# Hybrid transformer block: layer norm, causal attention, mixture of experts, state-space layer

A Trainium2 kernel in raw Bass, and a series of changes to it. Each change is traced through the code, then its result is given.

The attention part runs 8 head pairs over 2 batches as 32 slots, `h = 4 * p + kk`, each of 12 score chunks. In a slot the Tensor engine forms scores for head `h` and outputs for head `h - 1`, the Scalar engine takes exponentials into `probs`, the Pool masks diagonal blocks, and the Vector engine takes row maxima and scales outputs. The even slots but the last also project the next unit's queries and keys through the two `misc` banks and split them into a high part and a low part (`qs`, `ks`, `k2`). Counting semaphores such as `hi_done`, `k_low`, `masked` and `out_used` order the engines, each wait naming a count computed from the slot, unit and chunk.

## The inputs

The reference program's inputs, by name, type and shape:

~~~text
L0_attn_a_x: float32 [2, 1024, 128]
L0_attn_a_W_qk: float32 [128, 2048]
L0_attn_a_W_out: float32 [1024, 128]
L0_attn_b_W_in: float32 [128, 512]
L0_attn_b_b_in: float32 [512]
L0_attn_b_conv_w: float32 [256, 3]
L0_attn_b_conv_b: float32 [256]
L0_attn_b_W_dt: float32 [256, 64]
L0_attn_b_b_dt: float32 [64]
L0_attn_b_W_B: float32 [256, 64]
L0_attn_b_b_B: float32 [64]
L0_attn_b_W_C: float32 [256, 64]
L0_attn_b_b_C: float32 [64]
L0_attn_b_W_si: float32 [64, 256]
L0_attn_b_b_si: float32 [256]
L0_attn_b_D: float32 [256]
L0_attn_b_W_out: float32 [256, 128]
L0_attn_b_b_out: float32 [128]
L0_ffn_gate_w: float32 [128, 16]
L0_ffn_gate_b: float32 [16]
L0_ffn_shared_wg: float32 [128, 64]
L0_ffn_shared_wu: float32 [128, 64]
L0_ffn_shared_wd: float32 [64, 128]
L0_ffn_experts_wg: float32 [16, 128, 64]
L0_ffn_experts_wu: float32 [16, 128, 64]
L0_ffn_experts_wd: float32 [16, 64, 128]
~~~

## The kernel

This version passes the check below. Parts that the changes do not touch are left out, as marked.

~~~python
from contextlib import ExitStack
import concourse.bass as bass
from concourse import mybir
FP32 = mybir.dt.float32
F32R = mybir.dt.float32r
BF16 = mybir.dt.bfloat16
I32 = mybir.dt.int32
ALU = mybir.AluOpType
ACT = mybir.ActivationFunctionType
AX = mybir.AxisListType
P = 128
BATCH, SEQ, D = 2, 1024, 128
TOKENS = BATCH * SEQ
TILES = TOKENS // P
BANK = 512
GROUPS = TOKENS // BANK
PER = BANK // P
EPS = 1e-5
HEADS, DH = 16, 64
PAIRS = HEADS // 2
QT = SEQ // P
BETA = DH ** -0.5
MASKED = -3.0e38
EXPERTS, INTER = 16, 64
STEPS = EXPERTS // 2 + 1
INNER, STATE, TAPS = 256, 64, 3
def wait(eng, sem, value):
    if not isinstance(value, int) or value > 0:
        eng.wait_ge(sem, value)
def bcast(ap, n):
    return ap.unsqueeze(2).to_broadcast([ap.shape[0], ap.shape[1], n])
class Scope:
# ... lines 33 to 39 left out
    def sb(self, name, shape, dt=FP32):
        return self.stack.enter_context(self.nc.sbuf_tensor(f"{self.tag}_{name}", shape, dt))
    def ps(self, name, n=1):
        banks = [self.stack.enter_context(self.nc.psum_tensor(f"{self.tag}_{name}{i}", [P, BANK], FP32))
                 for i in range(n)]
        return banks if n > 1 else banks[0]
    def sem(self, name):
        return self.stack.enter_context(self.nc.semaphore(f"{self.tag}_{name}"))
def layernorm_transposed(nc, tag, k, residual=None, load=None):
    with Scope(nc, tag) as s:
        tp = s.ps("tp", GROUPS)
# ... lines 51 to 65 left out
        with nc.Block() as block:
            if load:
                @block.sync
                def _(sp):
                    load(sp, x_loaded)
            @block.vector
            def _(dve):
                for n in range(GROUPS):
                    if load:
                        dve.wait_ge(x_loaded[n], 16)
                    dve.reduce_sum(cols(tot, n), grp(k.x, n), AX.X).then_inc(summed, 1)
                dve.wait_ge(summed, GROUPS)
                dve.tensor_scalar(mean[:, :], tot[:, :], 1.0 / D, None, ALU.mult).then_inc(meaned, 1)
                dve.wait_ge(meaned, 1)
                for n in range(GROUPS):
                    dve.tensor_tensor(grp(k.xn, n), grp(k.x, n), bcast(cols(mean, n), D),
                                      ALU.subtract).then_inc(centred, 1)
                for n in range(GROUPS):
                    dve.wait_ge(squared, n + 1)
                    dve.reduce_sum(cols(tot, n), grp(sq, n), AX.X).then_inc(summed, 1)
                dve.wait_ge(summed, 2 * GROUPS)
                dve.tensor_scalar(var[:, :], tot[:, :], 1.0 / D, EPS, ALU.mult, ALU.add).then_inc(varied, 1)
                dve.wait_ge(rooted, 1)
                dve.reciprocal(rstd[:, :], sd[:, :]).then_inc(inverted, 1)
                dve.wait_ge(inverted, 1)
                for n in range(GROUPS):
                    dve.tensor_tensor(grp(k.xn, n), grp(k.xn, n), bcast(cols(rstd, n), D),
                                      ALU.mult).then_inc(normed, 1)
                for n in range(GROUPS):
                    dve.wait_ge(high, n + 1)
                    c = slice(n * BANK, (n + 1) * BANK)
                    dve.tensor_tensor(k.xlo[:, c], tp[n][:, :], k.xhi[:, c].bitcast(FP32),
                                      ALU.subtract).then_inc(low, 1)
                if residual is not None:
                    dve.wait_ge(normed, GROUPS)
                    dve.tensor_tensor(residual[:, :, :], k.x[:, :, :], k.xn[:, :, :], ALU.add)
            @block.scalar
            def _(act):
                for n in range(GROUPS):
                    act.wait_ge(centred, n + 1)
                    act.activation(grp(sq, n), grp(k.xn, n), ACT.Square).then_inc(squared, 1)
                act.wait_ge(varied, 1)
                act.activation(sd[:, :], var[:, :], ACT.Sqrt).then_inc(rooted, 1)
                for n in range(GROUPS):
                    act.wait_ge(transposed, n + 1)
                    act.activation(k.xhi[:, n * BANK:(n + 1) * BANK], tp[n][:, :], ACT.Copy).then_inc(high, 1)
            @block.tensor
            def _(pe):
                for n in range(GROUPS):
                    pe.wait_ge(normed, n + 1)
                    for j in range(PER):
                        last = pe.transpose(tp[n][:, j * P:(j + 1) * P], k.xn[:, n * PER + j, :], k.ident[:, :])
                    last.then_inc(transposed, 1)
HALF = QT // 2
SCORE_CHUNKS = [(j, j, HALF) for j in range(HALF)] + [(j, max(j, HALF), QT) for j in range(QT)]
NCHUNK = len(SCORE_CHUNKS)
CHUNK_AT = [P * sum(b - a for _, a, b in SCORE_CHUNKS[:c]) for c in range(NCHUNK + 1)]
DIAGONAL = [c for c, (j, a, _) in enumerate(SCORE_CHUNKS) if a == j]
FIRST_HALF_STEPS = HALF
MAX_CHUNKS = [(i, 0, i + 1) for i in range(HALF)]
for _i in range(HALF, QT):
    MAX_CHUNKS += [(_i, 0, HALF), (_i, HALF, _i + 1)]
NMAX = len(MAX_CHUNKS)
MAX_PER_STEP = [1, 1, 1, 1, 1, 2, 2, 2, 1, 0, 0, 0]
MAX_FIRST = [sum(MAX_PER_STEP[:c]) for c in range(NCHUNK)]
PROJ_STEPS = [0, 2, 4, 6]
KNAT_STEPS = [2, 5]
MROW_STEP = 9
PROLOGUE_FILLS = 7
BODY_FILLS = [5, 3, 5, 3]
def attention(nc, k, w_qk):
    with Scope(nc, "at") as s:
# ... lines 138 to 160 left out
        scores_ready, exp_done, masked = s.sem("scores_ready"), s.sem("exp_done"), s.sem("masked")
        av_done, ln_done = s.sem("av_done"), s.sem("ln_done")
        inv_done, out_used = s.sem("inv_done"), s.sem("out_used")
        wq_view = w_qk.rearrange("d (a c) -> d a c", a=2)
        def rows(l):
            return slice(DH * l, DH * l + DH)
        def fill_no(slot, i):
            return i if slot < 0 else PROLOGUE_FILLS + sum(BODY_FILLS[:slot]) + i
        def bank_of(slot, i):
            return fill_no(slot, i) % 2
        def fills(p):
            def unit_proj(slot, unit):
                return [(slot, i, lo_done, 4 * unit + 2 * i + 2) for i in range(2)] + \
                    [(slot, i, hi_done, 8 * unit + 2 * i + 2) for i in (2, 3)]
            def unit_knat(slot, first, unit):
                return [(slot, first + i, knat_done, 2 * unit + i + 1) for i in range(2)]
            if p is None:
                return unit_proj(-1, 0) + unit_knat(-1, 4, 0) + [(-1, 6, mrow_done, 1)]
            found = unit_proj(0, 2 * p + 1) + [(0, 4, mrow_done, 4 * p + 2)]
            found += unit_knat(1, 0, 2 * p + 1) + [(1, 2, mrow_done, 4 * p + 3)]
            more = not is_last(p)
            found += (unit_proj(2, 2 * p + 2) if more else []) + [(2, 4, mrow_done, 4 * p + 4)]
            return found + (unit_knat(3, 0, 2 * p + 2) + [(3, 2, mrow_done, 4 * p + 5)] if more else [])
        def wait_fill_free(eng, p, slot, i):
            first = isinstance(p, int) and p == 0
            before = [] if slot < 0 else fills(None) if first else fills(p - 1)
# ... lines 187 to 194 left out
        def slots(emit, eng):
            for kk in range(4):
                emit(0, kk)
            with eng.Fori(1, PAIRS - 1) as p:
                for kk in range(4):
                    emit(p, kk)
            for kk in range(4):
                emit(PAIRS - 1, kk)
        def is_last(p, kk=3):
            return isinstance(p, int) and p == PAIRS - 1 and kk >= 3
        def next_unit(p, kk):
            return 2 * p + (1 if kk < 2 else 2)
        def no_prep(p, kk):
            return isinstance(p, int) and p == PAIRS - 1 and kk >= 2
        with nc.Block() as block:
            @block.sync
            def _(sp):
                def load_w(p):
                    wait(sp, w_split, 2 * p)
                    sp.dma_start(w_raw[:, :, :], wq_view[:, :, bass.ds(p * P, P)]).then_inc(w_loaded, 16)
                def duplicate(u, unit):
                    sp.wait_ge(hi_done, unit * 8 + 4)
                    for l in range(2):
                        sp.dma_start(q2[u][l][rows(l), :].bitcast(FP32),
                                     qs[u][l][rows(l), :].bitcast(FP32)).then_inc(dup_done, 16)
                    sp.wait_ge(hi_done, unit * 8 + 8)
                    for l in range(2):
                        sp.dma_start(ks[u][l][rows(1 - l), :].bitcast(FP32),
                                     ks[u][l][rows(l), :].bitcast(FP32)).then_inc(dup_done, 16)
                load_w(0)
                duplicate(0, 0)
                def body(p):
                    duplicate(1, 2 * p + 1)
                    if not is_last(p):
                        load_w(p + 1)
                        duplicate(0, 2 * p + 2)
                body(0)
                with sp.Fori(1, PAIRS - 1) as p:
                    body(p)
                body(PAIRS - 1)
                sp.wait_ge(dup_done, 64 * 2 * PAIRS)
            @block.gpsimd
            def _(pool):
                pool.memset(maskb[:, :], 0.0).then_inc(consts, 1)
                pool.memset(identb[:, :], 0.0).then_inc(consts, 1)
                pool.memset(neg_block[:, :, :], 0.0).then_inc(consts, 1)
                for u in range(2):
                    pool.memset(k_nat[u][:, :, 1, :], 1.0).then_inc(consts, 1)
                pool.wait_ge(consts, 5)
                pool.affine_select(out=maskb[:, :], in_=maskb[:, :], compare_op=ALU.is_ge, fill=MASKED,
                                   base=0, pattern=[[-1, P]], channel_multiplier=1).then_inc(consts, 1)
                pool.affine_select(out=identb[:, :], in_=identb[:, :], compare_op=ALU.not_equal, fill=1.0,
                                   base=0, pattern=[[-1, P]], channel_multiplier=1).then_inc(consts, 1)
                pool.affine_select(out=neg_block[:, :, :], in_=neg_block[:, :, :], compare_op=ALU.not_equal,
                                   fill=-1.0, base=0, pattern=[[-1, QT], [0, P]],
                                   channel_multiplier=1).then_inc(consts, 1)
                def split_w(p):
                    pool.wait_ge(w_loaded, 16 * (p + 1))
                    wait(pool, proj_ready, 8 * p)
                    pool.sem_inc(pool_turns, 1)
                    pool.tensor_copy(w_hi[:, :, :], w_raw[:, :, :]).then_inc(w_split, 1)
                    pool.wait_ge(w_split, 2 * p + 1)
                    pool.sem_inc(pool_turns, 1)
                    pool.tensor_tensor(w_lo[:, :, :], w_raw[:, :, :], w_hi[:, :, :].bitcast(FP32),
                                       ALU.subtract).then_inc(w_split, 1)
                def k_low_half(u, unit, i, before=None):
                    c = slice((i % 2) * BANK, (i % 2 + 1) * BANK)
                    pool.wait_ge(hi_done, 8 * unit + 2 * i + 2)
                    pool.sem_inc(pool_turns, 1)
                    pool.wait_ge(kt_done, 2 * unit + i - 1)
                    pool.sem_inc(pool_turns, 1)
                    for l in range(2):
                        if l == 1 or before is not None:
                            pool.wait_ge(*((k_low, 4 * unit + 2 * (i - 2) + 1) if l else before))
                            pool.sem_inc(pool_turns, 1)
                        pool.tensor_tensor(k2[u][l][rows(l), c], k_t[rows(l), c], ks[u][l][rows(l), c].bitcast(FP32),
                                           ALU.subtract).then_inc(k_low, 1)
                split_w(0)
                k_low_half(0, 0, 2, (w_split, 2))
                k_low_half(0, 0, 3, (k_low, 2))
                pool.wait_ge(k_low, 4)
                def slot(p, kk):
                    h = 4 * p + kk
                    if kk == 1 and not is_last(p):
                        split_w(p + 1)
                    prepare = kk % 2 == 0 and not no_prep(p, kk)
                    def between(i, before):
                        unit = next_unit(p, kk)
                        k_low_half((kk // 2 + 1) % 2, unit, i, before)
                        pool.wait_ge(k_low, 4 * unit + 2 * (i - 1))
                        pool.sem_inc(pool_turns, 1)
                    for c in DIAGONAL:
                        if prepare and c == NCHUNK - QT // 2:
                            between(2, (masked, len(DIAGONAL) * h + DIAGONAL.index(c)))
                        pool.wait_ge(exp_done, NCHUNK * h + c + 1)
                        pool.sem_inc(pool_turns, 1)
                        v = probs[:, CHUNK_AT[c]:CHUNK_AT[c] + P]
                        pool.affine_select(out=v, in_=v, compare_op=ALU.is_ge, fill=0.0, base=0,
                                           pattern=[[1, P]], channel_multiplier=-1).then_inc(masked, 1)
                    if prepare:
                        between(3, (masked, len(DIAGONAL) * (h + 1)))
                slots(slot, pool)
            @block.scalar
            def _(act):
                def proj_half(p, slot_no, u, unit, i):
                    bank = bank_of(slot_no, i)
                    act.wait_ge(proj_ready, 4 * unit + i + 1)
                    c = slice((i % 2) * BANK, (i % 2 + 1) * BANK)
                    if i >= 2:
                        if i == 2:
                            wait(act, k_low, 4 * unit)
                        act.activation(k_t[:, c], misc[bank][:, :], ACT.Copy).then_inc(kt_done, 1)
                    dst = qs if i < 2 else ks
                    for l in range(2):
                        act.activation(dst[u][l][rows(l), c], misc[bank][rows(l), :], ACT.Copy)\
                           .then_inc(hi_done, 1)
                def knat_half(p, slot_no, u, unit, i):
                    bank = bank_of(slot_no, i)
                    act.wait_ge(knat_ps_ready, 2 * unit + (i % 4) + 1)
                    act.activation(k_nat[u][:, HALF * (i % 4):HALF * (i % 4 + 1), 0::2, :],
                                   misc[bank][:, :].rearrange("p (t l d) -> p t l d", t=HALF, l=2),
                                   ACT.Copy).then_inc(knat_done, 1)
                def invert(g, l, half):
                    act.wait_ge(av_done, NCHUNK * g + (NCHUNK if half else FIRST_HALF_STEPS))
                    act.activation(inv[rows(l), half, :], out_ps[half][rows(1 - l), :], ACT.Ln).then_inc(ln_done, 1)
                    act.wait_ge(ln_done, 2 * g + half + 1)
                    act.activation(inv[rows(l), half, :], inv[rows(l), half, :], ACT.Exp, scale=-1.0)\
                       .then_inc(inv_done, 1)
                act.preload_act_table_set("natural_log_exp_and_others")
                for i in range(4):
                    proj_half(0, -1, 0, 0, i)
                for i in range(2):
                    bank = bank_of(-1, 4 + i)
                    act.wait_ge(knat_ps_ready, i + 1)
                    act.activation(k_nat[0][:, HALF * i:HALF * (i + 1), 0::2, :],
                                   misc[bank][:, :].rearrange("p (t l d) -> p t l d", t=HALF, l=2),
                                   ACT.Copy).then_inc(knat_done, 1)
                def slot(p, kk):
                    h = 4 * p + kk
                    zero = isinstance(p, int) and p == 0
                    for c in range(NCHUNK):
                        act.wait_ge(scores_ready, NCHUNK * h + c + 1)
                        if not (zero and kk == 0):
                            act.wait_ge(av_done, NCHUNK * (h - 1) + c + 1)
                        a, b = CHUNK_AT[c], CHUNK_AT[c + 1]
                        bank = (NCHUNK * kk + c) % 2
                        act.activation(probs[:, a:b], sc_ps[bank][:, 0:b - a], ACT.Exp, scale=BETA)\
                           .then_inc(exp_done, 1)
                        if c == 0 and not (zero and kk < 2):
                            invert(h - 2, kk % 2, 1)
                        if c == FIRST_HALF_STEPS and not (zero and kk == 0):
                            invert(h - 1, (kk + 1) % 2, 0)
                        if not no_prep(p, kk):
                            unit, u = next_unit(p, kk), (kk // 2 + 1) % 2
                            if kk % 2 == 0 and c - 1 in PROJ_STEPS:
                                proj_half(p, kk, u, unit, PROJ_STEPS.index(c - 1))
                            if kk % 2 == 1 and c - 1 in KNAT_STEPS:
                                knat_half(p, kk, u, unit, KNAT_STEPS.index(c - 1))
                slots(slot, act)
                invert(4 * PAIRS - 2, 0, 1)
                invert(4 * PAIRS - 1, 1, 0)
                invert(4 * PAIRS - 1, 1, 1)
            @block.vector
            def _(dve):
                for u in range(2):
                    for l in range(2):
                        o = DH * (1 - l)
                        dve.memset(q2[u][l][o:o + DH, :].bitcast(FP32), 0.0).then_inc(rows_set, 1)
                        dve.memset(k2[u][l][o:o + DH, :].bitcast(FP32), 0.0).then_inc(rows_set, 1)
                dve.wait_ge(rows_set, 8)
                for u in range(2):
                    for l in range(2):
                        o = DH * (1 - l)
                        dve.memset(k2[u][l][o:o + QT, :].bitcast(FP32), 1.0).then_inc(rows_set, 1)
                def low_half(p, slot_no, u, unit, i):
                    bank = bank_of(slot_no, i)
                    c = slice(i * BANK, (i + 1) * BANK)
                    for l in range(2):
                        dve.wait_ge(hi_done, 8 * unit + 2 * i + l + 1)
                        dve.tensor_tensor(qs[u][l][rows(1 - l), c], misc[bank][rows(l), :],
                                          qs[u][l][rows(l), c].bitcast(FP32), ALU.subtract).then_inc(lo_done, 1)
                def maxima(h, kk, c):
                    i, a, b = MAX_CHUNKS[c]
                    dst = row_max[:, kk % 2, i:i + 1] if i < HALF else half_max[:, kk % 2, i - HALF, (a > 0):(a > 0) + 1]
                    dve.wait_ge(max_ready, NMAX * h + c + 1)
                    dve.reduce_max(dst, max_ps[(NMAX * kk + c) % 2][:, 0:(b - a) * P], AX.X).then_inc(max_taken, 1)
                def join_maxima(h, kk):
                    dve.wait_ge(max_taken, NMAX * (h + 1))
                    dve.reduce_max(row_max[:, kk % 2, HALF:QT], half_max[:, kk % 2, :, :], AX.X)\
                       .then_inc(row_max_done, 1)
                def max_row(h, p, slot_no, i, u, l):
                    bank = bank_of(slot_no, i)
                    dve.wait_ge(row_max_t, h + 1)
                    o = DH * (1 - l)
                    mt = misc[bank][0:QT, 0:P].unsqueeze(1).to_broadcast([QT, QT, P])
                    dve.tensor_tensor(q2[u][l][o:o + QT, :].rearrange("r (i q) -> r i q", i=QT), mt,
                                      neg_block[:, :, :], ALU.mult)\
                       .then_inc(mrow_done, 1)
                def scale_out(g, p, kk, half):
                    l = kk % 2
                    dve.wait_ge(inv_done, 2 * g + half + 1)
                    at = p * (BATCH * SEQ) + (kk // 2) * SEQ + half * BANK
                    dve.tensor_tensor(k.attn_t[rows(l), bass.ds(at, BANK)], out_ps[half][rows(l), :],
                                      inv[rows(l), half, :], ALU.mult).then_inc(out_used, 1)
                for i in range(2):
                    low_half(0, -1, 0, 0, i)
                for c in range(NMAX):
                    maxima(0, 0, c)
                join_maxima(0, 0)
                dve.wait_ge(consts, 8)
                dve.wait_ge(rows_set, 12)
                max_row(0, 0, -1, 6, 0, 0)
                def slot(p, kk):
                    h = 4 * p + kk
                    zero = isinstance(p, int) and p == 0
                    nk = (kk + 1) % 4
                    for c in range(NCHUNK):
                        if not is_last(p, kk):
                            for m in range(MAX_FIRST[c], MAX_FIRST[c] + MAX_PER_STEP[c]):
                                maxima(h + 1, nk, m)
                        if c == 1 and not (zero and kk < 2):
                            scale_out(h - 2, p if kk >= 2 else p - 1, (kk + 2) % 4, 1)
                        if c == FIRST_HALF_STEPS + 1 and not (zero and kk == 0):
                            scale_out(h - 1, p if kk >= 1 else p - 1, (kk + 3) % 4, 0)
                        if kk % 2 == 0 and not no_prep(p, kk) and c - 2 in PROJ_STEPS[:2]:
                            low_half(p, kk, (kk // 2 + 1) % 2, next_unit(p, kk), PROJ_STEPS.index(c - 2))
                        if c == MROW_STEP - 1 and not is_last(p, kk):
                            join_maxima(h + 1, nk)
                    if not is_last(p, kk):
                        max_row(h + 1, p, kk, BODY_FILLS[kk] - 1, nk // 2, nk % 2)
                slots(slot, dve)
                last = PAIRS - 1
                scale_out(4 * PAIRS - 2, last, 2, 1)
                scale_out(4 * PAIRS - 1, last, 3, 0)
                scale_out(4 * PAIRS - 1, last, 3, 1)
            @block.tensor
            def _(pe):
                def project(p, slot_no, b, unit, i):
                    bank = wait_fill_free(pe, p, slot_no, i)
                    a = i // 2
                    c = slice(b * SEQ + (i % 2) * BANK, b * SEQ + (i % 2 + 1) * BANK)
# ... lines 436 to 439 left out
                def turn_k(p, slot_no, first, unit, i):
                    bank = wait_fill_free(pe, p, slot_no, first + i)
                    pe.wait_ge(kt_done, 2 * unit + i + 1)
                    for t in range(HALF):
                        j = HALF * i + t
# ... lines 445 to 447 left out
                def max_scores(h, kk, c):
                    i, a, b = MAX_CHUNKS[c]
                    u, l = kk // 2, kk % 2
                    n = (NMAX * kk + c) % 2
                    wait(pe, max_taken, NMAX * h + c - 1)
                    diag = b == i + 1
                    pe_last = pe.matmul(max_ps[n][:, 0:(b - a) * P], qs[u][l][:, i * P:(i + 1) * P],
                                        ks[u][l][:, a * P:b * P], start=True, stop=not diag)
                    if diag:
                        o = (i - a) * P
                        pe_last = pe.matmul(max_ps[n][:, o:o + P], identb[:, :], maskb[:, :], start=False, stop=True)
                    pe_last.then_inc(max_ready, 1)
                def wait_unit(unit):
                    pe.wait_ge(hi_done, 8 * (unit + 1))
                    pe.wait_ge(lo_done, 4 * (unit + 1))
                    pe.wait_ge(dup_done, 64 * (unit + 1))
                def turn_max(h, kk, p, slot_no, i):
                    bank = wait_fill_free(pe, p, slot_no, i)
                    pe.wait_ge(row_max_done, h + 1)
                    pe.transpose(misc[bank][0:QT, 0:P], row_max[:, kk % 2, :], k.ident[:, :])\
                      .then_inc(row_max_t, 1)
                def scores(h, kk, c):
                    j, a, b = SCORE_CHUNKS[c]
                    u, l = kk // 2, kk % 2
                    n = (NCHUNK * kk + c) % 2
                    if c == 0:
                        pe.wait_ge(mrow_done, h + 1)
                        if kk % 2 == 0:
                            pe.wait_ge(k_low, 2 * (h + 2))
                    wait(pe, exp_done, NCHUNK * h + c - 1)
                    o = sc_ps[n][:, 0:(b - a) * P]
                    pe.matmul(o, ks[u][l][:, j * P:(j + 1) * P], qs[u][l][:, a * P:b * P], start=True, stop=False)
                    pe.matmul(o, k2[u][l][:, j * P:(j + 1) * P], q2[u][l][:, a * P:b * P], start=False, stop=True)\
                      .then_inc(scores_ready, 1)
                def outputs(g, kk, c):
                    j, a, b = SCORE_CHUNKS[c]
                    u, l = kk // 2, kk % 2
                    half = int(c >= FIRST_HALF_STEPS)
                    if c == 0:
                        pe.wait_ge(masked, len(DIAGONAL) * (g + 1) - 2)
                    if c >= NCHUNK - 2:
                        pe.wait_ge(masked, len(DIAGONAL) * g + DIAGONAL.index(c) + 1)
                    if c in (0, FIRST_HALF_STEPS):
                        wait(pe, out_used, 2 * g + half - 1)
                    o = (a - half * HALF) * P
                    kn = k_nat[u][:, j, l:l + 2, :].rearrange("p l d -> p (l d)")
                    pe.matmul(out_ps[half][:, o:o + (b - a) * P], kn, probs[:, CHUNK_AT[c]:CHUNK_AT[c + 1]],
                              start=(j == 0), stop=(c in (FIRST_HALF_STEPS - 1, NCHUNK - 1)))\
                      .then_inc(av_done, 1)
                pe.wait_ge(w_split, 2)
                for i in range(4):
                    project(0, -1, 0, 0, i)
# ... lines 500 to 506 left out
                turn_max(0, 0, 0, -1, 6)
                def slot(p, kk):
                    h = 4 * p + kk
                    zero = isinstance(p, int) and p == 0
                    nk = (kk + 1) % 4
                    for c in range(NCHUNK):
                        if not (zero and kk == 0):
                            if c == 0 and kk % 2 == 1:
                                pe.wait_ge(knat_done, 2 * (2 * p + kk // 2 + 1))
                            outputs(h - 1, (kk + 3) % 4, c)
                        scores(h, kk, c)
                        if not is_last(p, kk):
                            if c == 0 and kk % 2 == 1:
                                wait_unit(next_unit(p, kk))
                            for m in range(MAX_FIRST[c], MAX_FIRST[c] + MAX_PER_STEP[c]):
                                max_scores(h + 1, nk, m)
                        if not no_prep(p, kk):
                            unit = next_unit(p, kk)
                            if kk % 2 == 0 and c in PROJ_STEPS:
                                if kk == 2 and c == PROJ_STEPS[0]:
                                    pe.wait_ge(w_split, 2 * (p + 2))
                                project(p, kk, (kk // 2 + 1) % 2, unit, PROJ_STEPS.index(c))
                            if kk % 2 == 1 and c in KNAT_STEPS:
                                turn_k(p, kk, 0, unit, KNAT_STEPS.index(c))
                        if c == MROW_STEP and not is_last(p, kk):
                            turn_max(h + 1, nk, p, kk, BODY_FILLS[kk] - 1)
# ... lines 533 to 535 left out
RING = 2
BUFS = 3
LAST = STEPS - 1
NSTEPS = STEPS * GROUPS
PREPARE = dict(centre=-21, square=-19, variance=-18, root=-16, norm=-16, residual=-15, turn=-14, high=-13,
               low=-13, logits=-10, sigmoid=-9, natural=-7, route1=-7, route2=-6, route3=-5, turn_w=-3,
               w_high=-2, w_low=-3)
FINISH = dict(add_up=1, centre=2, square=4, variance=5, root=6, norm=6, turn=7, high=8, low=8)
SOURCE_TILES = [[-23, -22.8, -22.6, -22.4], [-20, -19, -18, -17], [-13, -10, -9, -6.5], [-6.4, -6.3, -6.2, -2.5]]
SOURCE_ADDED = [-22, -12.5, -4.5, -1.3]
ORDER = ["source", "add_up"] + list(PREPARE)
# ... lines 547 to 558 left out
class GroupNorm:
# ... lines 560 to 566 left out
    def centre(self, dve, n, x):
        dve.reduce_sum(self.tot[:, :], x, AX.X).then_inc(self.small, 1)
        dve.wait_ge(self.small, 4 * n + 1)
        dve.tensor_scalar(self.mean[:, :], self.tot[:, :], 1.0 / D, None, ALU.mult).then_inc(self.small, 1)
        dve.wait_ge(self.small, 4 * n + 2)
        dve.tensor_tensor(self.xc[:, :, :], x, bcast(self.mean[:, :], D), ALU.subtract).then_inc(self.centred, 1)
    def variance(self, dve, n):
        dve.wait_ge(self.squared, n + 1)
# ... lines 575 to 577 left out
    def norm(self, dve, n):
        dve.wait_ge(self.rooted, n + 1)
        dve.reciprocal(self.rstd[:, :], self.sd[:, :]).then_inc(self.small, 1)
        dve.wait_ge(self.small, 4 * n + 4)
        wait(dve, self.turned, n)
        dve.tensor_tensor(self.xn[:, :, :], self.xc[:, :, :], bcast(self.rstd[:, :], D), ALU.mult)\
           .then_inc(self.normed, 1)
    def low_part(self, dve, n, lo, hi, bank):
        dve.wait_ge(self.high, n + 1)
        dve.tensor_tensor(lo, bank[:, :], hi.bitcast(FP32), ALU.subtract).then_inc(self.low, 1)
    def square(self, act, n):
        act.wait_ge(self.centred, n + 1)
        act.activation(self.sq[:, :, :], self.xc[:, :, :], ACT.Square).then_inc(self.squared, 1)
    def root(self, act, n):
        act.wait_ge(self.varied, n + 1)
        act.activation(self.sd[:, :], self.var[:, :], ACT.Sqrt).then_inc(self.rooted, 1)
    def high_part(self, act, n, hi, bank):
        act.wait_ge(self.turned, n + 1)
        act.activation(hi, bank[:, :], ACT.Copy).then_inc(self.high, 1)
    def turn(self, pe, n, bank, ident):
        pe.wait_ge(self.normed, n + 1)
        for t in range(PER):
            last = pe.transpose(bank[:, t * P:(t + 1) * P], self.xn[:, t, :], ident[:, :])
        last.then_inc(self.turned, 1)
def mixture(nc, tag, k, f, source, source_ready=None, weights=None, next_norm=False, store=None, prefetch=None):
    with Scope(nc, tag) as s:
        g_ps, u_ps, wb_ps, acc, misc = s.ps("g", RING), s.ps("u", RING), s.ps("wb"), s.ps("acc"), s.ps("misc", 2)
# ... lines 605 to 649 left out
        with nc.Block() as block:
            @block.tensor
            def _(pe):
                def up(out, hi, lo, st, n):
                    wh = hi[:, 2 * st:2 * st + 2, :].rearrange("p e i -> p (e i)")
                    wl = lo[:, 2 * st:2 * st + 2, :].rearrange("p e i -> p (e i)")
# ... lines 656 to 658 left out
                def down(g):
                    n, st = divmod(g, STEPS)
                    pe.wait_ge(hid_ready, g + 1)
                    if st == 0:
                        wait(pe, acc_used, n)
                    for t in range(PER):
                        last = pe.matmul(acc[:, t * P:(t + 1) * P], hid[g % BUFS][:, t * P:(t + 1) * P],
# ... lines 666 to 668 left out
                def spread(g):
                    n, st = divmod(g, STEPS)
                    if st == 0:
                        pe.wait_ge(wt_low, n + 1)
                    wait(pe, wb_copied, LAST * n + st)
                    pe.matmul(wb_ps[:, :], f.sel[:, st, :], f.wt[:, cols(n)],
                              start=True, stop=True).then_inc(wb_ready, 1)
                def step(g):
# ... lines 677 to 687 left out
                    if st == 0:
                        pe.wait_ge(before.low, n + 1)
                    wait(pe, gated, g - RING + 1)
                    up(g_ps[r], f.wg_hi, f.wg_lo, st, n).then_inc(g_ready, 1)
                    if g == 0:
                        spread(0)
                        spread(1)
                    elif ahead(g + 1):
                        spread(g + 1)
                    wait(pe, hid_ready, g - RING + 1)
                    up(u_ps[r], f.wu_hi, f.wu_lo, st, n).then_inc(u_ready, 1)
                    if g > 1:
                        down(g - 2)
                def emit(piece, n, kind):
# ... lines 702 to 707 left out
                    elif piece == "turn" and kind == "prepare":
                        wait(pe, nat_read, n)
                        before.turn(pe, n, misc[0], k.ident)
                    elif piece == "turn":
                        if n == 0:
                            pe.wait_ge(before.low, GROUPS)
                        else:
                            pe.wait_ge(nat_read, GROUPS)
                            pe.wait_ge(after.low, n)
                        after.turn(pe, n, misc[0], k.ident)
                    elif piece == "logits":
                        if n == 0 and weights:
                            pe.wait_ge(low_split, 1)
                        pe.wait_ge(before.low, n + 1)
                        wait(pe, wt_low, n)
                        o = misc[1][0:EXPERTS, :]
                        pe.matmul(o, f.gate_hi[:, :], k.xhi[:, cols(n)], start=True, stop=False)
# ... lines 725 to 727 left out
                    elif piece == "natural":
                        pe.wait_ge(scored, n + 1)
                        if next_norm:
                            wait(pe, after.low, n - 2)
                        for t in range(PER):
                            last = pe.transpose(misc[0][:, t * EXPERTS:(t + 1) * EXPERTS],
# ... lines 734 to 742 left out
            def _(act):
                def copy_weights(g):
                    n, st = divmod(g, STEPS)
                    act.wait_ge(wb_ready, LAST * n + st + 1)
                    wait(act, weighted, LAST * n + st - 1)
                    act.activation(wb[(LAST * n + st) % 2][:, :], wb_ps[:, :], ACT.Copy).then_inc(wb_copied, 1)
                def step(g):
# ... lines 750 to 753 left out
                    act.wait_ge(g_ready, g + 1)
                    wait(act, hid_ready, g - BUFS + 1)
                    act.activation(gate[g % BUFS][:, :], g_ps[g % RING][:, :], ACT.Silu).then_inc(gated, 1)
                    if ahead(g + 1):
                        copy_weights(g + 1)
                def emit(piece, n, kind):
# ... lines 760 to 772 left out
                    elif piece == "sigmoid":
                        act.wait_ge(logit_ready, n + 1)
                        wait(act, nat_ready, n)
                        act.activation(score_t[:, :], misc[1][0:EXPERTS, :], ACT.Sigmoid, bias=f.gate_b[:, :])\
                           .then_inc(scored, 1)
# ... lines 778 to 788 left out
            def _(dve):
# ... lines 790 to 801 left out
                def step(g):
# ... lines 803 to 810 left out
                    dve.wait_ge(u_ready, g + 1)
                    wait(dve, down_done, g - BUFS + 1)
                    left = prod[r] if st < LAST else gate[r]
                    dve.tensor_tensor(hid[r][:, :], left[:, :], u_ps[g % RING][:, :], ALU.mult).then_inc(hid_ready, 1)
                def emit(piece, n, kind):
# ... lines 816 to 829 left out
                    elif piece == "norm":
                        if norm is before:
                            wait(dve, summed, n)
                        norm.norm(dve, n)
                        if weights and n == 0 and norm is before:
                            for i, (lo, hi, src) in enumerate(((f.gate_lo[:, :], f.gate_hi[:, :], gate_raw[:, :]),
                                                               (f.wg_lo[:, :, :], f.wg_hi[:, :, :], raw["wg"][:, :, :]),
                                                               (f.wu_lo[:, :, :], f.wu_hi[:, :, :], raw["wu"][:, :, :]))):
                                dve.wait_ge(split, i + 1)
                                dve.tensor_tensor(lo, src, hi.bitcast(FP32), ALU.subtract).then_inc(low_split, 1)
                    elif piece == "low":
                        norm.low_part(dve, n, k.xlo[:, cols(n)], k.xhi[:, cols(n)], misc[0])
# ... lines 842 to 880 left out
            def _(pool):
                if weights:
                    pool.iota(iota_i[:, :, :], pattern=[[0, PER], [1, EXPERTS]], base=0, channel_multiplier=0)\
                        .then_inc(iota_made, 1)
                    pool.memset(sel[:, :, :], 0.0).then_inc(sel_made, 1)
                    for i, (half, top) in enumerate(((0, 0), (0, 32), (1, 0), (1, 32))):
                        pool.wait_ge(sel_made, i + 1)
                        v = sel[top:top + EXPERTS, :, half * INTER:(half + 1) * INTER]
                        pool.affine_select(out=v, in_=v, compare_op=ALU.not_equal, fill=1.0, base=-half,
                                           pattern=[[-2, EXPERTS // 2], [0, INTER]], channel_multiplier=1)\
                            .then_inc(sel_made, 1)
                    pool.wait_ge(sel_made, 5)
                def step(g):
                    if g is None or g == NSTEPS:
                        return
                    n, st = divmod(g, STEPS)
                    if st < LAST:
                        pool.wait_ge(gated, g + 1)
                        pool.wait_ge(wb_copied, LAST * n + st + 1)
                        wait(pool, hid_ready, g - BUFS + 1)
                        pool.tensor_tensor(prod[g % BUFS][:, :], gate[g % BUFS][:, :],
                                           wb[(LAST * n + st) % 2][:, :], ALU.mult)\
                            .then_inc(weighted, 1)
                def emit(piece, n, kind):
                    wait(pool, summed, n)
                    pool.wait_ge(before.normed, n + 1)
                    pool.tensor_tensor(grp(k.xr, n), grp(k.x, n), before.xn[:, :, :], ALU.add).then_inc(summed, 1)
                interleave(("residual",), emit, step)
            if weights or store is not None:
                @block.sync
                def _(sp):
                    if weights:
                        sp.dma_start(gate_raw[:, :], weights["gate_w"]).then_inc(loaded, 16)
                        sp.dma_start(f.gate_b[:, :], weights["gate_b"].rearrange("(e a) -> e a", a=1)).then_inc(loaded, 16)
                        for n in ("wg", "wu"):
                            sp.dma_start(raw[n][:, 0:EXPERTS, :], weights[f"experts_{n}"].rearrange("e d i -> d e i"))\
                              .then_inc(loaded, 16)
                            sp.dma_start(raw[n][:, EXPERTS, :], weights[f"shared_{n}"]).then_inc(loaded, 16)
                        sp.dma_start(f.wd[:, 0:EXPERTS // 2, :],
                                     weights["experts_wd"].rearrange("(p e) i d -> (e i) p d", e=2)).then_inc(loaded, 16)
                        sp.dma_start(f.wd[0:INTER, EXPERTS // 2, :], weights["shared_wd"]).then_inc(loaded, 16)
                        if prefetch:
                            prefetch(sp)
                        sp.wait_ge(loaded, 16 * 8)
                    if store is not None:
                        for n in range(GROUPS):
                            sp.wait_ge(acc_used, n + 1)
                            sp.dma_start(grp(store, n), grp(k.x, n)).then_inc(stored, 16)
                        sp.wait_ge(stored, 16 * GROUPS)
class StateSpaceWeights:
    def __init__(self, s, ins):
        KT = INNER // P
# ... lines 933 to 964 left out
def state_space(nc, k, v, z):
    KT = INNER // P
    PAD = TAPS - 1
    with Scope(nc, "ss") as s:
# ... lines 969 to 993 left out
        N_IN = 2 * KT * GROUPS
        with nc.Block() as block:
            @block.gpsimd
            def _(pool):
                for c in range(KT):
                    pool.memset(xm[c][:, :, 0:PAD], 0.0).then_inc(padded, 1)
# ... lines 1000 to 1148 left out
                def _(sp):
                    sp.dma_start(out_view, t[:, :, :]).then_inc(done, 16)
                    sp.wait_ge(done, 16)
# ... lines 1152 to 1160 left out
            def _(pool):
                pool.memset(k.ident[:, :], 0.0).then_inc(ident_made, 1)
                pool.wait_ge(ident_made, 1)
                pool.affine_select(out=k.ident[:, :], in_=k.ident[:, :], compare_op=ALU.not_equal, fill=1.0,
                                   base=0, pattern=[[-1, P]], channel_multiplier=1)
# ... lines 1166 to 1177 left out
def rest(nc, k, r, ins, pick, out_view, dump, stop_after):
    KT = INNER // P
# ... lines 1180 to 1202 left out
            def _(sp):
                sp.dma_start(w_out[:, :, :], ins["attn_a_W_out"].rearrange("(p r) n -> r p n", r=P)).then_inc(w_loaded, 16)
# ... lines 1205 to 1217 left out
def kernel(**inputs):
# ... lines 1219 to 1223 left out
    for name, a in inputs.items():
        a = np.ascontiguousarray(a)
        arrays[f"in_{name}"] = a
        ins[name[len("L0_"):]] = nc.dram_tensor(f"in_{name}", a.shape, mybir.dt.from_np(a.dtype),
                                                kind="ExternalInput").ap()
    out = nc.dram_tensor("out", (BATCH, SEQ, D), FP32, kind="ExternalOutput").ap()
# ... lines 1230 to 1233 left out
~~~

## The check

Each version is built for the chip and then run in the instruction-level simulator with its race detector on. The run must end, and the outputs must be finite and agree with the reference within bounds. A version can fail by a data race (a PSUM bank conflict among them), a semaphore race, a deadlock, NaN or inf, wrong values, a read of memory that it has not written, or a refusal by the build. The simulator fills memory that was never written with NaN and refuses most reads of bytes that still belong to an earlier tile.

## Change 1, to the kernel above

~~~diff
--- before.py
+++ after.py
@@ -277,22 +277,18 @@
                     h = 4 * p + kk
                     if kk == 1 and not is_last(p):
                         split_w(p + 1)
-                    prepare = kk % 2 == 0 and not no_prep(p, kk)
-                    def between(i, before):
-                        unit = next_unit(p, kk)
-                        k_low_half((kk // 2 + 1) % 2, unit, i, before)
-                        pool.wait_ge(k_low, 4 * unit + 2 * (i - 1))
-                        pool.sem_inc(pool_turns, 1)
                     for c in DIAGONAL:
-                        if prepare and c == NCHUNK - QT // 2:
-                            between(2, (masked, len(DIAGONAL) * h + DIAGONAL.index(c)))
+                        if kk % 2 == 0 and not no_prep(p, kk) and c in (HALF + 4, HALF + 5):
+                            i = c - HALF - 2
+                            k_low_half((kk // 2 + 1) % 2, next_unit(p, kk), i,
+                                       (masked, len(DIAGONAL) * h + DIAGONAL.index(c)))
+                            pool.wait_ge(k_low, 4 * next_unit(p, kk) + 2 * (i - 1))
+                            pool.sem_inc(pool_turns, 1)
                         pool.wait_ge(exp_done, NCHUNK * h + c + 1)
                         pool.sem_inc(pool_turns, 1)
                         v = probs[:, CHUNK_AT[c]:CHUNK_AT[c] + P]
                         pool.affine_select(out=v, in_=v, compare_op=ALU.is_ge, fill=0.0, base=0,
                                            pattern=[[1, P]], channel_multiplier=-1).then_inc(masked, 1)
-                    if prepare:
-                        between(3, (masked, len(DIAGONAL) * (h + 1)))
                 slots(slot, pool)
             @block.scalar
             def _(act):
@@ -412,7 +408,7 @@
                         if not is_last(p, kk):
                             for m in range(MAX_FIRST[c], MAX_FIRST[c] + MAX_PER_STEP[c]):
                                 maxima(h + 1, nk, m)
-                        if c == 1 and not (zero and kk < 2):
+                        if c == 2 and not (zero and kk < 2):
                             scale_out(h - 2, p if kk >= 2 else p - 1, (kk + 2) % 4, 1)
                         if c == FIRST_HALF_STEPS + 1 and not (zero and kk == 0):
                             scale_out(h - 1, p if kk >= 1 else p - 1, (kk + 3) % 4, 0)
~~~

The change issues the Pool's second `k_low_half` before the mask of chunk `HALF + 5` instead of after the last mask, and moves the Vector engine's second-half `scale_out` from step 1 to step 2. Two things are to be checked: whether `hi_done` and `kt_done` reach the Pool's counts without a cycle through `masked`, and whether `out_used` still orders `scale_out` before `out_ps[1]` is overwritten.

The call for `i` = 3 needs `hi_done` at `8 * unit + 8` and `kt_done` at `2 * unit + 2`. The Scalar engine raises both in `proj_half` index 3, issued after the exponential of chunk 7; index 2 follows chunk 5. Through step 7 the Tensor engine's only `masked` wait is in `outputs(h - 1, ...)` at chunk 0, for `8 * h - 2`, a count that masks of earlier slots alone reach. The Vector engine never waits on `masked`. The `before` counts are `8 * h + 4` and `8 * h + 5`, and four and five masks of this slot stand ahead of the two calls. The Pool awaits no mask it has yet to issue.

`scale_out(h - 2, ..., 1)` brings `out_used` to `2 * (h - 1)`. The first write of `out_ps[1]` in slot `h` is `outputs(h - 1, ...)` at chunk 4, which waits for `2 * g + half - 1`, the same number. At step 2 one more maximum, number 2, stands ahead of `scale_out`; its matmul is issued at the Tensor engine's step 2, before that wait. The read precedes the overwrite, and the count arrives.

Verdict: it passes the check.

Result: the version passed the check.

## Change 2, on top of change 1

~~~diff
--- before.py
+++ after.py
@@ -170,8 +170,7 @@
             return fill_no(slot, i) % 2
         def fills(p):
             def unit_proj(slot, unit):
-                return [(slot, i, lo_done, 4 * unit + 2 * i + 2) for i in range(2)] + \
-                    [(slot, i, hi_done, 8 * unit + 2 * i + 2) for i in (2, 3)]
+                return [(slot, i, lo_done, 8 * unit + 2 * i + 2) for i in range(4)]
             def unit_knat(slot, first, unit):
                 return [(slot, first + i, knat_done, 2 * unit + i + 1) for i in range(2)]
             if p is None:
@@ -257,33 +256,12 @@
                     pool.sem_inc(pool_turns, 1)
                     pool.tensor_tensor(w_lo[:, :, :], w_raw[:, :, :], w_hi[:, :, :].bitcast(FP32),
                                        ALU.subtract).then_inc(w_split, 1)
-                def k_low_half(u, unit, i, before=None):
-                    c = slice((i % 2) * BANK, (i % 2 + 1) * BANK)
-                    pool.wait_ge(hi_done, 8 * unit + 2 * i + 2)
-                    pool.sem_inc(pool_turns, 1)
-                    pool.wait_ge(kt_done, 2 * unit + i - 1)
-                    pool.sem_inc(pool_turns, 1)
-                    for l in range(2):
-                        if l == 1 or before is not None:
-                            pool.wait_ge(*((k_low, 4 * unit + 2 * (i - 2) + 1) if l else before))
-                            pool.sem_inc(pool_turns, 1)
-                        pool.tensor_tensor(k2[u][l][rows(l), c], k_t[rows(l), c], ks[u][l][rows(l), c].bitcast(FP32),
-                                           ALU.subtract).then_inc(k_low, 1)
                 split_w(0)
-                k_low_half(0, 0, 2, (w_split, 2))
-                k_low_half(0, 0, 3, (k_low, 2))
-                pool.wait_ge(k_low, 4)
                 def slot(p, kk):
                     h = 4 * p + kk
                     if kk == 1 and not is_last(p):
                         split_w(p + 1)
                     for c in DIAGONAL:
-                        if kk % 2 == 0 and not no_prep(p, kk) and c in (HALF + 4, HALF + 5):
-                            i = c - HALF - 2
-                            k_low_half((kk // 2 + 1) % 2, next_unit(p, kk), i,
-                                       (masked, len(DIAGONAL) * h + DIAGONAL.index(c)))
-                            pool.wait_ge(k_low, 4 * next_unit(p, kk) + 2 * (i - 1))
-                            pool.sem_inc(pool_turns, 1)
                         pool.wait_ge(exp_done, NCHUNK * h + c + 1)
                         pool.sem_inc(pool_turns, 1)
                         v = probs[:, CHUNK_AT[c]:CHUNK_AT[c] + P]
@@ -297,8 +275,6 @@
                     act.wait_ge(proj_ready, 4 * unit + i + 1)
                     c = slice((i % 2) * BANK, (i % 2 + 1) * BANK)
                     if i >= 2:
-                        if i == 2:
-                            wait(act, k_low, 4 * unit)
                         act.activation(k_t[:, c], misc[bank][:, :], ACT.Copy).then_inc(kt_done, 1)
                     dst = qs if i < 2 else ks
                     for l in range(2):
@@ -364,11 +340,15 @@
                         dve.memset(k2[u][l][o:o + QT, :].bitcast(FP32), 1.0).then_inc(rows_set, 1)
                 def low_half(p, slot_no, u, unit, i):
                     bank = bank_of(slot_no, i)
-                    c = slice(i * BANK, (i + 1) * BANK)
+                    c = slice((i % 2) * BANK, (i % 2 + 1) * BANK)
                     for l in range(2):
                         dve.wait_ge(hi_done, 8 * unit + 2 * i + l + 1)
-                        dve.tensor_tensor(qs[u][l][rows(1 - l), c], misc[bank][rows(l), :],
-                                          qs[u][l][rows(l), c].bitcast(FP32), ALU.subtract).then_inc(lo_done, 1)
+                        if i < 2:
+                            dst, hi = qs[u][l][rows(1 - l), c], qs[u][l][rows(l), c]
+                        else:
+                            dst, hi = k2[u][l][rows(l), c], ks[u][l][rows(l), c]
+                        dve.tensor_tensor(dst, misc[bank][rows(l), :], hi.bitcast(FP32), ALU.subtract)\
+                           .then_inc(lo_done, 1)
                 def maxima(h, kk, c):
                     i, a, b = MAX_CHUNKS[c]
                     dst = row_max[:, kk % 2, i:i + 1] if i < HALF else half_max[:, kk % 2, i - HALF, (a > 0):(a > 0) + 1]
@@ -392,7 +372,7 @@
                     at = p * (BATCH * SEQ) + (kk // 2) * SEQ + half * BANK
                     dve.tensor_tensor(k.attn_t[rows(l), bass.ds(at, BANK)], out_ps[half][rows(l), :],
                                       inv[rows(l), half, :], ALU.mult).then_inc(out_used, 1)
-                for i in range(2):
+                for i in range(4):
                     low_half(0, -1, 0, 0, i)
                 for c in range(NMAX):
                     maxima(0, 0, c)
@@ -412,7 +392,7 @@
                             scale_out(h - 2, p if kk >= 2 else p - 1, (kk + 2) % 4, 1)
                         if c == FIRST_HALF_STEPS + 1 and not (zero and kk == 0):
                             scale_out(h - 1, p if kk >= 1 else p - 1, (kk + 3) % 4, 0)
-                        if kk % 2 == 0 and not no_prep(p, kk) and c - 2 in PROJ_STEPS[:2]:
+                        if kk % 2 == 0 and not no_prep(p, kk) and c - 2 in PROJ_STEPS:
                             low_half(p, kk, (kk // 2 + 1) % 2, next_unit(p, kk), PROJ_STEPS.index(c - 2))
                         if c == MROW_STEP - 1 and not is_last(p, kk):
                             join_maxima(h + 1, nk)
@@ -455,7 +435,7 @@
                     pe_last.then_inc(max_ready, 1)
                 def wait_unit(unit):
                     pe.wait_ge(hi_done, 8 * (unit + 1))
-                    pe.wait_ge(lo_done, 4 * (unit + 1))
+                    pe.wait_ge(lo_done, 8 * (unit + 1))
                     pe.wait_ge(dup_done, 64 * (unit + 1))
                 def turn_max(h, kk, p, slot_no, i):
                     bank = wait_fill_free(pe, p, slot_no, i)
@@ -468,8 +448,6 @@
                     n = (NCHUNK * kk + c) % 2
                     if c == 0:
                         pe.wait_ge(mrow_done, h + 1)
-                        if kk % 2 == 0:
-                            pe.wait_ge(k_low, 2 * (h + 2))
                     wait(pe, exp_done, NCHUNK * h + c - 1)
                     o = sc_ps[n][:, 0:(b - a) * P]
                     pe.matmul(o, ks[u][l][:, j * P:(j + 1) * P], qs[u][l][:, a * P:b * P], start=True, stop=False)
~~~

The change moves the subtraction that fills the low part of `k2` from the Pool engine to `low_half` on the Vector engine, reading `misc`, and replaces the `k_low` waits with larger `lo_done` counts. Two things are to be checked: whether `lo_done` in `fills` frees each `misc` bank only after its last reader, and whether `wait_unit` orders every `k2` write before `scores` reads it.

A half `i` in `misc` is read by the Scalar copies, then by two `low_half` subtractions. These raise `lo_done` eight times per unit, so `8 * unit + 2 * i + 2` is the second subtraction of half `i`. It waited for `hi_done` `8 * unit + 2 * i + 2`, the last high copy; the `k_t` copy stands ahead of that one on the Scalar queue, and the Trainium skill's PSUM page calls Scalar and Vector queues strict FIFO. The bank is free at that count. Subtractions at steps 2 and 4 free the banks for `project` at steps 4 and 6, and step 6 frees the one for `turn_max` at step 9.

The `k2` writes are among those eight. `wait_unit` asks for `8 * (unit + 1)` in the odd slot, one slot before that unit's `scores`. For unit 0, `scores` waits for `mrow_done` 1, raised by `max_row` behind all eight subtractions on the Vector queue. Overwriting is ordered too: index 2's `hi_done` follows the exponential of chunk 5, hence every earlier slot's `scores`.

Verdict: it passes the check.

Result: the version passed the check.

## Change 3, on top of change 1

~~~diff
--- before.py
+++ after.py
@@ -270,9 +270,8 @@
                         pool.tensor_tensor(k2[u][l][rows(l), c], k_t[rows(l), c], ks[u][l][rows(l), c].bitcast(FP32),
                                            ALU.subtract).then_inc(k_low, 1)
                 split_w(0)
-                k_low_half(0, 0, 2, (w_split, 2))
-                k_low_half(0, 0, 3, (k_low, 2))
-                pool.wait_ge(k_low, 4)
+                k_low_half(0, 0, 2)
+                k_low_half(0, 0, 3)
                 def slot(p, kk):
                     h = 4 * p + kk
                     if kk == 1 and not is_last(p):
~~~

The change removes the prologue's `before` waits from the two `k_low_half` calls on the Pool engine, and the closing wait for `k_low` to reach 4. Two things are to be checked: whether Pool instructions that may now overlap touch no bytes that need ordering in `w_lo`, `k_t`, `ks` and `k2`, and whether each remaining `k_low` count still identifies the writes its waiter needs.

The first call waits for `hi_done` 6, which needs projections that the Tensor engine issues behind `pe.wait_ge(w_split, 2)`, so the `w_lo` write is complete. Within a call, `l` = 1 still waits for `l` = 0. The new overlap is `i` = 2, `l` = 1 with `i` = 3, `l` = 0, since the Trainium skill's GPSIMD page says consecutive Pool instructions are no barrier between cores. The former writes `k2[0][1]` rows 64 to 127, columns 0 to 511; the latter writes `k2[0][0]` rows 0 to 63, columns 512 to 1023. Their `k_t` and `ks` inputs are disjoint likewise and written by neither, so no order is needed.

The prologue makes four increments. Count 3, before the last subtraction, is the three others. Count 4, for `scores` and for the Scalar engine's `4 * unit` with `unit` 1, is all four. The fifth needs `kt_done` 3, which follows that Scalar wait, and `masked` 4, which follows chunk 0's `scores`. Count 5 in the next unit therefore includes its own `l` = 0. Every count keeps its meaning.

Verdict: it passes the check.

Result: the version passed the check.

## Change 4, to the kernel above

~~~diff
--- before.py
+++ after.py
@@ -301,8 +301,6 @@
                     act.wait_ge(proj_ready, 4 * unit + i + 1)
                     c = slice((i % 2) * BANK, (i % 2 + 1) * BANK)
                     if i >= 2:
-                        if i == 2:
-                            wait(act, k_low, 4 * unit)
                         act.activation(k_t[:, c], misc[bank][:, :], ACT.Copy).then_inc(kt_done, 1)
                     dst = qs if i < 2 else ks
                     for l in range(2):
~~~

The change removes the Scalar engine's wait on `k_low` before `proj_half` copies a new unit's first half into `k_t`. Two things are to be checked: whether the remaining waits order the Pool's `k_low_half` reads of the previous unit's `k_t` before that copy, and whether the `turn_k` reads of `k_t` are complete before it through `proj_ready`.

In an even slot `h` the first-half copy into `k_t` follows the Scalar engine's wait for `scores_ready` `12 * h + 6`, because `PROJ_STEPS[2]` is 4 and the call comes at chunk 5. Chunk 0's `scores` in that slot waits for `k_low` at `2 * (h + 2)`. With `h = 4 * p` that is `4 * (2 * p + 1)`, and with `h = 4 * p + 2` it is `4 * (2 * p + 2)`: both are `4 * unit` for the unit being projected. The next `k_low` increment needs `kt_done` `2 * unit + 1`, raised by this very copy, so the count means that every Pool subtraction of earlier units is complete. For unit 0 the removed count was 0, where `wait` emits nothing.

`turn_k` for the previous unit is called in the odd slot before, at steps 2 and 5, or for unit 0 in the prologue. `project` for the new half comes at step 4 of slot `h`, later in Tensor engine order, and the copy waits for `proj_ready` `4 * unit + 3`. The Trainium skill's TensorE page says matmuls complete in program order, and a transpose is one, so those reads of `k_t` are over.

Verdict: it passes the check.

Result: the version passed the check.
